# A change to a kernel

A Trainium2 kernel in raw Bass. Each change is traced through the code before it is run; then its result is given, and at the end why.

## The inputs

From the reference program:

~~~python
kernel_name = 'mk_vit_tower_cls_d2_tok_img1024_r4_761f64'
~~~

The reference program's inputs, by name, type and shape:

~~~text
x: float32 [16, 3, 96, 96]
cls_tok: float32 [1, 1, 256]
L0_tok_Wp: float32 [768, 256]
L0_tok_bp: float32 [256]
L0_tok_ln1_g: float32 [768]
L0_tok_ln1_b: float32 [768]
L0_tok_ln2_g: float32 [256]
L0_tok_ln2_b: float32 [256]
L0_attn_Wq: float32 [256, 256]
L0_attn_bq: float32 [256]
L0_attn_Wk: float32 [256, 256]
L0_attn_bk: float32 [256]
L0_attn_Wv: float32 [256, 256]
L0_attn_bv: float32 [256]
L0_attn_Wo: float32 [256, 256]
L0_attn_bo: float32 [256]
L0_ffn_centroids: float32 [8, 256]
L0_ffn_ln_g: float32 [8, 256]
L0_ffn_ln_b: float32 [8, 256]
L0_ffn_w1: float32 [8, 1024, 256]
L0_ffn_b1: float32 [8, 1024]
L0_ffn_w2: float32 [8, 256, 1024]
L0_ffn_b2: float32 [8, 256]
L1_attn_w_q: float32 [256, 256]
L1_attn_w_k: float32 [256, 256]
L1_attn_w_v: float32 [256, 256]
L1_attn_w_o: float32 [256, 256]
L1_ffn_router_w: float32 [256, 8]
L1_ffn_router_b: float32 [8]
L1_ffn_w1: float32 [8, 256, 2048]
L1_ffn_w2: float32 [8, 1024, 256]
~~~

## The kernel

This version passes the check below. Parts that the changes do not touch are left out, as marked.

~~~python
from contextlib import ExitStack
import numpy as np
import concourse.bass as bass
from concourse import mybir
P = 128
IMAGES, CHANNELS, SIDE, PATCH = 16, 3, 96, 16
GRID = SIDE // PATCH
SEQ = GRID * GRID + 1
TOKENS = IMAGES * SEQ
TILES = -(-TOKENS // P)
ROWS = TILES * P
D = 256
DC = D // P
PD = PATCH * PATCH * CHANNELS
PC = PD // P
HEADS, HD = 16, 16
PAIRS = IMAGES // 2
PW = 2 * SEQ
HALF = TOKENS // 2
QPAD = 64
EXPERTS, FF = 8, 1024
FC = FF // P
WIN = P
WINDOWS = (TOKENS - EXPERTS) // WIN + EXPERTS
MIN_WINDOWS = -(-TOKENS // WIN)
DUMP = WINDOWS * WIN
SLOTS = DUMP + P
EPS = 1e-5
SCALE = HD ** -0.5
NEG = -1e30
HALF_EVEN = 12582912.0
F32 = mybir.dt.float32
BF16 = mybir.dt.bfloat16
I32 = mybir.dt.int32
ALU = mybir.AluOpType
ACT = mybir.ActivationFunctionType
AX = mybir.AxisListType
def constant_columns():
    p = np.arange(P)[:, None]
    token = np.arange(ROWS).reshape(TILES, P).T
    inv_freq = 1.0 / 10000.0 ** (np.arange(0, HD, 2, dtype=np.float32) / HD)
    angle = np.outer(np.arange(SEQ, dtype=np.float32), inv_freq.astype(np.float32))
    freq = (np.arange(P) % HD) // 2
    sign = np.where(np.arange(P) % 2 == 0, -1.0, 1.0)[:, None]
    q = np.arange(P) % QPAD
    causal = np.where(np.arange(SEQ)[None, :] > q[:, None], NEG, 0.0)
    valid = (token < TOKENS)
    image = np.where(valid, token // SEQ, -1)
    is_patch = valid & (token % SEQ != 0)
    flat = np.arange(ROWS)
    tables = {
        "ident": np.eye(P),
        "minus_half": np.full((P, TILES), -0.5),
        "cos": np.cos(angle).T[freq],
        "sin": sign * np.sin(angle).T[freq],
        "causal": np.tile(causal, (1, 8)),
        "head4": ((p // HD) % 4 == np.arange(4)[None, :]),
        "head2": ((p // SEQ) == (np.arange(D)[None, :] // HD) % 2),
        "of_image": (image[:, :, None] == np.arange(IMAGES)).reshape(P, -1),
        "is_patch": is_patch,
        "valid": valid,
        "pad_slot": np.where(valid, 0, DUMP + token - TOKENS),
        "earlier": np.triu(np.ones((P, P)), 1),
        "ones": np.ones((P, P)),
        "first": np.broadcast_to(EXPERTS - np.arange(EXPERTS), (P, EXPERTS)),
        "full": np.broadcast_to(WIN * np.arange(TILES), (P, TILES)),
        "upto": np.broadcast_to(np.tril(np.ones((EXPERTS, EXPERTS))).reshape(-1), (P, EXPERTS * EXPERTS)),
        "window": np.broadcast_to(np.arange(WINDOWS + 1), (P, WINDOWS + 1)),
        "tiles_before": np.broadcast_to(np.tril(np.ones((TILES, TILES)), -1).reshape(-1), (P, TILES * TILES)),
    }
    row_tables = {
        "image_of": (flat // SEQ)[None, :] == np.arange(IMAGES)[:, None],
        "patch_row": np.pad(np.stack([(flat % SEQ == 0), (flat % SEQ != 0)]), ((0, IMAGES - 2), (0, 0))),
    }
    where, at = {}, 0
    for name, table in tables.items():
        where[name] = (at, at + table.shape[1])
        at += table.shape[1]
    join = lambda ts: np.concatenate([np.asarray(t, np.float32) for t in ts.values()], 1)
    return join(tables), join(row_tables), where
CONST, CONST_ROWS, CONST_AT = constant_columns()
CONST_FIRST = P + TILES
def vit_tower(nc, xp, cls_ln2b, Wp, ln1, bp, ln2_g, const, const_rows, wa0, ba0, wo0, bo0, cent, w1_0, w2_0, par_0, b2_0,
              wa1, router, router_b, w1_1, w2_1, out):
    with ExitStack() as ctx:
        def sb(name, shape, dt=F32):
            return ctx.enter_context(nc.sbuf_tensor(name, shape, dt))
        def sem(name):
            return ctx.enter_context(nc.semaphore(name))
        slots_in = nc.dram_tensor("slots_in", [SLOTS, D], F32)
        slots_out = nc.dram_tensor("slots_out", [SLOTS, D], F32)
        cst = sb("cst", [P, CONST.shape[1]])
        def table(name, rows=P):
            a, b = CONST_AT[name]
            return cst[0:rows, a:b]
        cst_rows = sb("cst_rows", CONST_ROWS.shape)
        image_of, patch_row = cst_rows[:, 0:ROWS], cst_rows[0:2, ROWS:2 * ROWS]
        ident = table("ident")
        identb = sb("identb", [P, P], BF16)
        causal_b = sb("causal_b", [P, 8 * SEQ], BF16)
        patches = sb("patches", [P, TILES, PD])
        wide = sb("wide", [P, IMAGES * D])
# ... lines 103 to 190 left out
        psum = ctx.enter_context(nc.psum_tensor("psum", [P, 8, 512], F32))
        block = None
        S = {}
        def s(name):
            if name not in S:
                S[name] = sem(name)
            return S[name]
        class Chain:
            def __init__(self, eng, name):
                self.eng, self.sem, self.n, self.base = eng, s(name), 0, 0
            def __call__(self, ins):
                ins.then_inc(self.sem, 1)
                self.n += 1
                self.eng.wait_ge(self.sem, self.base + self.n)
            def post(self, ins):
                ins.then_inc(self.sem, 1)
                self.n += 1
                return self.n
            def until(self, ticket):
                self.eng.wait_ge(self.sem, ticket)
            def loop(self, index, per):
                self.start, self.per = self.n, per
                self.base = index * per
            def again(self, offset):
                self.n = self.start + offset
            def end(self, count):
                self.base, self.n = 0, self.start + count
        for name in ("dve_own", "act_own", "pool_own"):
            s(name)
# ... lines 220 to 244 left out
        ZEROED = 32
# ... lines 246 to 263 left out
        EMBED_STAGES = ([("patch", 0), ("patch", 1), ("patch_norm", 0), ("patch", 2), ("patch_norm", 1), ("patch", 3),
# ... lines 265 to 267 left out
        POWERS_OF = {"patch": 0, "y": 1, "h": 2}
        NORMS = 3 * TILES
        EMBED_POWERS = [stage for stage in EMBED_STAGES if stage[0] in POWERS_OF]
# ... lines 271 to 275 left out
            def mean_of(kind, i):
                return mv3[:, POWERS_OF[kind], i, 0:1]
            def rstd_of(kind, i):
                return rstd3[:, POWERS_OF[kind], i:i + 1]
            def statistics(kind, i, src, groups=1):
                width = src.shape[-1] // groups
                for g in range(groups):
                    counted = do.post(nc.vector.bn_stats(stats[:, i, g, :], src[:, g * width:(g + 1) * width]))
                do.until(counted)
                do(nc.vector.bn_aggr(mv3[:, POWERS_OF[kind], i, :], stats[:, i, 0:groups, :]))
                nc.vector.tensor_scalar(veps3[:, POWERS_OF[kind], i:i + 1], mv3[:, POWERS_OF[kind], i, 1:2], EPS, None,
                                        ALU.add).then_inc(s("veps_ready"), 1)
            def power_done(kind, i):
                dve.wait_ge(s("rstd_ready"), EMBED_POWERS.index((kind, i)) + 1)
# ... lines 290 to 328 left out
        def embed_gpsimd(pool):
            pool.wait_ge(s("in_first"), 16)
            for n, (kind, i) in enumerate(EMBED_POWERS):
                k = POWERS_OF[kind]
                pool.wait_ge(s("veps_ready"), n + 1)
                nc.gpsimd.tensor_tensor(rstd3[:, k, i:i + 1], veps3[:, k, i:i + 1], table("minus_half")[:, 0:1],
                                        ALU.pow).then_inc(s("rstd_ready"), 1)
        def two_banks(c):
            b = 2 * (c % 2)
            return psum[:, b:b + 2, :].rearrange("p b n -> p (b n)")[:, 0:ROWS]
        def patch_banks(i):
            b = 2 * (i % 2)
            return psum[:, b:b + 2, :].rearrange("p b n -> p (b n)")[:, 0:PD]
        def tile_bank(i):
            return psum[:, i, 0:D]
        def embed_scalar(act, do):
# ... lines 345 to 347 left out
            act.wait_ge(s("in_first"), 16)
            nc.scalar.activation(identb[:], ident, ACT.Copy)
            for i in range(TILES):
                if i == 1:
# ... lines 352 to 357 left out
            act.wait_ge(s("in_const"), 32)
            nc.scalar.activation(causal_b[:], table("causal"), ACT.Copy).then_inc(s("identb_ready"), 1)
        def embed_tensor(pe):
            def turn(i):
                pe.wait_ge(s("patch_normed"), i + 1)
                if i >= 2:
                    pe.wait_ge(s("patchT"), i - 1)
                for c in range(PC):
                    last = nc.tensor.transpose(patch_banks(i)[:, c * P:(c + 1) * P], patches[:, i, c * P:(c + 1) * P], ident)
                last.then_inc(s("patchT_ps"), 1)
            def embed(i):
                pe.wait_ge(s("patchT"), i + 1)
                if i == 0:
                    pe.wait_ge(s("wpg_ready"), PC)
                if i >= 2:
                    pe.wait_ge(s("y_read"), i - 1)
                for c in range(PC):
                    last = nc.tensor.matmul(psum[:, 4 + i % 2, 0:D], patchT[:, c, i * P:(i + 1) * P], wpg_s[:, c, :],
                                            start=(c == 0), stop=(c == PC - 1))
                last.then_inc(s("y_ps"), 1)
            def row_constants(i):
                if i >= 2:
                    pe.wait_ge(s("h_made"), i - 1)
                nc.tensor.matmul(psum[:, 6 + i % 2, 0:D], patch_row[:, i * P:(i + 1) * P], cls_s[:],
                                 start=True, stop=True).then_inc(s("cls_ps"), 1)
            pe.wait_ge(s("in_first"), 16)
            turn(0)
            turn(1)
            pe.wait_ge(s("in_embed"), 32)
            pe.wait_ge(s("ln1b_ready"), PC)
            for c in range(PC):
                last = nc.tensor.matmul(psum[:, 7, 0:D], ln1b_s[:, c, :], wp_s[:, c, :], start=(c == 0), stop=(c == PC - 1))
            last.then_inc(s("bias_ps"), 1)
            embed(0)
            turn(2)
            pe.wait_ge(s("in_const"), 32)
            pe.wait_ge(s("in_rows"), 48)
            row_constants(0)
            pe.wait_ge(s("bias_row"), 1)
            row_constants(1)
            for i in range(1, TILES):
                embed(i)
                if i + 2 < TILES:
                    turn(i + 2)
                if i >= 2:
                    row_constants(i)
            turn_tensor(pe, x, "x_attn0", "turn_a0")
        def turn_tensor(pe, src, ready, tag):
            for i in range(TILES):
                pe.wait_ge(s(ready), i + 1)
                for c in range(DC):
                    last = nc.tensor.transpose(psum[:, i, c * P:(c + 1) * P], src[:, i, c * P:(c + 1) * P], ident)
                last.then_inc(s(tag + "_ps"), 1)
        def turn_scalar(act, dst, tag):
            for i in range(TILES):
                act.wait_ge(s(tag + "_ps"), i + 1)
                nc.scalar.activation(dst[:, :, i * P:(i + 1) * P], psum[:, i, 0:DC * P].rearrange("p (c n) -> p c n", n=P),
                                     ACT.Copy).then_inc(s(tag), 1)
        def bank(b, parts=P):
            return psum[0:parts, b, :]
        def reused(engine, semaphore, count):
            if not (isinstance(count, int) and count <= 0):
                engine.wait_ge(semaphore, count)
        def attention(layer):
            done = layer * PAIRS
            L = f"_a{layer}"
            src = xT if layer == 0 else xTb
            weights = wa0_s if layer == 0 else wq1_s
            Q, K, V = (0, 1, 4) if layer == 0 else (0, 1, 2)
            halves = range(2)
            values = [("v", V, c, half) for half in halves for c in range(DC)]
            def queries_keys(half):
                groups = (Q, Q + 2, K, K + 2) if layer == 0 else (Q, K)
                return [("qk", g, c, half) for c in range(DC) for g in groups]
            by_key = [("t", p) for p in range(PAIRS)]
            units = values + queries_keys(0) + by_key + queries_keys(1)
            def read_count(upto, kind):
                return sum(unit[0] == kind for unit in units[:upto + 1])
            def unit_psum(n, parts=P):
                return psum[0:parts, n % 8, :]
            def project_tensor(pe):
                for n, unit in enumerate(units):
                    if n >= 8:
                        kind = units[n - 8][0]
                        pe.wait_ge(s(f"{kind}_read" + L), read_count(n - 8, kind))
                    if unit[0] == "t":
                        p = unit[1]
                        pe.wait_ge(s("v_read" + L), DC * (p // (PAIRS // 2) + 1))
                        for j in range(2):
                            for c in range(DC):
                                last = nc.tensor.transpose(
                                    unit_psum(n, PW)[:, j * D + c * P:j * D + (c + 1) * P],
                                    vT[:, c, 2 * p + j, :, :].rearrange("p o k -> p (o k)"), ident)
                    else:
                        _, g, c, half = unit
                        for k in range(DC):
                            last = nc.tensor.matmul(unit_psum(n)[:, 0:HALF], weights[:, k, g, c * P:(c + 1) * P],
                                                    src[:, k, half * HALF:(half + 1) * HALF], start=(k == 0), stop=(k == DC - 1))
                    last.then_inc(s("unit" + L), 1)
            def values_twice(c, half):
                return vT[:, c, half * IMAGES // 2:(half + 1) * IMAGES // 2, :, :]
            def twice(tokens):
                return tokens.rearrange("p (i o k) -> p i o k", o=1, k=SEQ).to_broadcast([P, IMAGES // 2, 2, SEQ])
            def project_vector(dve):
                count = 0
                for n, unit in enumerate(units):
                    if unit[0] == "v" and layer == 1:
                        _, g, c, half = unit
                        dve.wait_ge(s("unit" + L), n + 1)
                        nc.vector.tensor_tensor(values_twice(c, half), twice(unit_psum(n)[:, 0:HALF]),
                                                twice(invT[:, half * HALF:(half + 1) * HALF]), ALU.mult).then_inc(s("v_read" + L), 1)
                    if unit[0] != "qk":
                        continue
                    _, g, c, half = unit
                    dve.wait_ge(s("unit" + L), n + 1)
                    if layer == 0:
                        turn, part = count // 2, count % 2
                        reused(dve, s("rotated"), turn - 1)
                        images = lambda a: a.rearrange("p (i k) -> p i k", k=SEQ)
                        nc.vector.scalar_tensor_tensor(
                            out=images(sc[:, turn % 2, part, :]), in0=images(unit_psum(n)[:, 0:HALF]), scalar=ba0_s[:, g, c:c + 1],
                            in1=table("sin" if part else "cos").rearrange("p (o k) -> p o k", o=1).to_broadcast([P, IMAGES // 2, SEQ]),
                            op0=ALU.add, op1=ALU.mult).then_inc(s("qk_read" + L), 1)
                    else:
                        dst = qr if g == Q else kr
                        nc.vector.tensor_tensor(dst[:, c, half * HALF:(half + 1) * HALF], unit_psum(n)[:, 0:HALF],
                                                invT[:, half * HALF:(half + 1) * HALF], ALU.mult).then_inc(s("qk_read" + L), 1)
                    count += 1
            def project_gpsimd(pool):
                if layer == 0:
# ... lines 488 to 498 left out
            def first_spreads(pool):
                pool.wait_ge(s("rotated") if layer == 0 else s("qk_read" + L), 2 * DC)
                spread_gpsimd(pool, 0, 0)
                spread_gpsimd(pool, 1, 1)
            def project_scalar(act):
                for n, unit in enumerate(units):
                    if unit[0] == "v" and layer == 0:
                        _, g, c, half = unit
                        act.wait_ge(s("unit" + L), n + 1)
                        nc.scalar.activation(values_twice(c, half), twice(unit_psum(n)[:, 0:HALF]), ACT.Identity,
                                             bias=ba0_s[:, 4, c:c + 1]).then_inc(s("v_read" + L), 1)
                    if unit[0] == "t":
                        p = unit[1]
                        act.wait_ge(s("unit" + L), n + 1)
                        nc.scalar.activation(vD[:, 2 * p:2 * p + 2, :], unit_psum(n, PW).rearrange("p (j d) -> p j d", d=D),
                                             ACT.Copy).then_inc(s("t_read" + L), 1)
            def scores_psum(buf):
                return psum[:, 2 * buf:2 * buf + 2, 0:8 * SEQ]
            def scores_tensor(pe, p, buf):
# ... lines 518 to 520 left out
                if layer == 1:
                    nc.tensor.matmul(bank(2 * buf)[:, 511:512], identb[:], identb[:, 0:1], start=True, stop=True)
                for c in range(DC):
                    columns = slice(c * 4 * SEQ, (c + 1) * 4 * SEQ)
                    for j in range(2):
                        rows = slice(64 * j, 64 * j + QPAD)
                        for r in range(2):
                            if layer == 0:
                                nc.tensor.matmul(bank(2 * buf + r)[rows, columns], identb[:, rows], causal_b[:, columns],
                                                 start=True, stop=False)
                            last = nc.tensor.matmul(bank(2 * buf + r)[rows, columns], qW[64 * r:64 * r + 64, buf, c, j, :],
                                                    kM[64 * r:64 * r + 64, buf, c, j, :, :].rearrange("p a k -> p (a k)"),
                                                    start=(layer == 1), stop=True)
                last.then_inc(s("sc_ps"), 1)
            def early(p):
                return isinstance(p, int) and p < 2
            def turn_probs_tensor(pe, p, buf):
                pe.wait_ge(s("exp"), done + p + 1)
                if not (isinstance(p, int) and p == 0):
                    pe.wait_ge(s("pT_ready"), done + p)
                for g in range(8):
                    last = nc.tensor.transpose(bank(4 + g // 4, PW)[:, (g % 4) * P:(g % 4 + 1) * P],
                                               prob[:, buf, 2 * g:2 * g + 2, :].rearrange("p a k -> p (a k)"), ident)
                last.then_inc(s("pT_ps"), 1)
            def output_tensor(pe, p, buf):
                pe.wait_ge(s("pT_ready"), done + p + 1)
                pe.wait_ge(s("vM_ready"), done + p + 1)
                dst = bank(6 + buf)
                for g in range(8):
                    r, c, hp = g // 4, (g // 2) % 2, g % 2
                    row = 64 * r + 32 * hp
                    for j in range(2):
                        nc.tensor.matmul(dst[row:row + 32, c * PW + j * SEQ:c * PW + (j + 1) * SEQ],
                                         vM[:, buf, j, c * P + row:c * P + row + 32],
                                         pT[:, buf, g, 64 * j:64 * j + SEQ], start=True, stop=True, tile_position=(0, row))
                    last = nc.tensor.matmul(dst[row:row + 32, (DC + c) * PW:(DC + c + 1) * PW], table("head2", PW)[:, 0:2 * HD],
                                            pT[:, buf, g, :].rearrange("p (j q) -> p j q", j=2)[:, :, 0:SEQ],
                                            start=True, stop=True, tile_position=(0, row))
                last.then_inc(s("o_ps"), 1)
            def tensor(pe):
                pe.wait_ge(s("identb_ready"), 1)
                project_tensor(pe)
# ... lines 563 to 574 left out
                def finish(i):
                    pe.wait_ge(s("o_read"), done + min(PAIRS, -(-(i + 1) * P // PW)))
                    if i == TILES - 1:
                        pe.wait_ge(s("pT_ready"), done + PAIRS)
                    for c in range(DC):
                        if layer == 0:
                            last = nc.tensor.matmul(tile_bank(i), oT[:, c, i * P:(i + 1) * P], wo0_s[:, c, :], start=(c == 0), stop=(c == DC - 1))
                        else:
                            last = nc.tensor.transpose(tile_bank(i)[:, c * P:(c + 1) * P], oT[:, c, i * P:(i + 1) * P], ident)
                    last.then_inc(s("finished" + L), 1)
                output_tensor(pe, PAIRS - 2, 0)
# ... lines 586 to 591 left out
            def softmax_vector(dve, p, buf):
                heads = lambda a: a.rearrange("p r (n k) -> p r n k", k=SEQ)
                dve.wait_ge(s("sc_ps"), done + p + 1)
                nc.vector.reduce_max(smax[:, buf], heads(scores_psum(buf)), AX.X).then_inc(s("smax"), 1)
                dve.wait_ge(s("smax"), done + p + 1)
                if not early(p):
                    dve.wait_ge(s("exp"), done + p - 1)
                nc.vector.tensor_tensor(heads(sc[:, buf]), heads(scores_psum(buf)),
                                        smax[:, buf].rearrange("p r (n o) -> p r n o", o=1).to_broadcast([P, 2, 8, SEQ]),
                                        ALU.subtract).then_inc(s("sc_read"), 1)
            def mask_values_vector(dve, p, buf):
                if not early(p):
                    dve.wait_ge(s("o_ps"), done + p - 1)
                nc.vector.tensor_tensor(vM[:, buf, :, :], vD[:, bass.ds(p * 2, 2), :],
                                        table("head2", PW).rearrange("p (o d) -> p o d", o=1).to_broadcast([PW, 2, D]),
                                        ALU.mult).then_inc(s("vM_ready"), 1)
            def output_vector(dve, p, buf):
                dve.wait_ge(s("o_ps"), done + p + 1)
                nc.vector.reciprocal(srec[:], bank(6 + buf)[:, DC * PW:2 * DC * PW]).then_inc(s("srec"), 1)
                dve.wait_ge(s("srec"), done + p + 1)
                dst = oT[:, :, bass.ds(p * PW, PW)]
                raw = bank(6 + buf)[:, 0:DC * PW].rearrange("p (c n) -> p c n", n=PW)
                rec = srec[:].rearrange("p (c n) -> p c n", n=PW)
                if layer == 0:
# ... lines 616 to 637 left out
            def spread_gpsimd(pool, p, buf):
                if not early(p):
                    pool.wait_ge(s("sc_ps"), done + p - 1)
                pair = lambda a: a[:, :, bass.ds(p * PW, PW)].rearrange("p c (j k) -> p c j k", k=SEQ)
                nc.gpsimd.tensor_copy(qW[:, buf, :, :, 0:SEQ], pair(qr))
                for c in range(DC):
                    last = nc.gpsimd.tensor_tensor(
                        kM[:, buf, c, :, :, :],
                        kr[:, c, bass.ds(p * PW, PW)].rearrange("p (j o k) -> p j o k", o=1, k=SEQ).to_broadcast([P, 2, 4, SEQ]),
                        table("head4").rearrange("p (o a u) -> p o a u", o=1, u=1).to_broadcast([P, 2, 4, SEQ]), ALU.mult)
                last.then_inc(s("kM_ready"), 1)
            def gpsimd(pool):
                project_gpsimd(pool)
                if layer == 1:
                    first_spreads(pool)
                pool.wait_ge(s("rotated") if layer == 0 else s("qk_read" + L), 4 * DC)
                with pool.Fori(1, PAIRS // 2) as u:
                    for b in range(2):
                        p = u * 2 + b
                        spread_gpsimd(pool, p, b)
            def scalar(act):
                def step(p, buf):
                    act.wait_ge(s("sc_read"), done + p + 1)
                    if not early(p):
                        act.wait_ge(s("pT_ps"), done + p - 1)
                    nc.scalar.activation(prob[:, buf].rearrange("p n k -> p (n k)"), sc[:, buf].rearrange("p r n -> p (r n)"), ACT.Exp,
                                         scale=SCALE if layer == 0 else qk_scale[:, 0:1]).then_inc(s("exp"), 1)
                    act.wait_ge(s("pT_ps"), done + p + 1)
                    if not early(p):
                        act.wait_ge(s("o_ps"), done + p - 1)
                    nc.scalar.activation(pT[:, buf], psum[0:PW, 4:6, :].rearrange("p b (g n) -> p (b g) n", n=P),
                                         ACT.Copy).then_inc(s("pT_ready"), 1)
# ... lines 670 to 672 left out
                with act.Fori(1, PAIRS // 2) as u:
                    for b in range(2):
                        step(u * 2 + b, b)
            return tensor, vector, gpsimd, scalar
        attn0 = attention(0)
        attn1 = attention(1)
        def moe(layer):
            L = f"_m{layer}"
# ... lines 681 to 683 left out
            HC = F1 // P
            def load_count(engine):
                return engine.value_load(winexp_i[0:1, WINDOWS + 1:WINDOWS + 2], min_val=MIN_WINDOWS, max_val=WINDOWS)
            def load_pairs(engine):
                return engine.value_load(winexp_i[0:1, WINDOWS + 2:WINDOWS + 3], min_val=-(-MIN_WINDOWS // 2), max_val=WINDOWS // 2)
            def load_seconds(engine):
                return engine.value_load(winexp_i[0:1, WINDOWS + 3:WINDOWS + 4], min_val=MIN_WINDOWS // 2, max_val=WINDOWS // 2)
            def windows(engine, body, before=None):
                engine.wait_ge(s("table" + L), 1)
                count = load_count(engine)
                pairs = load_pairs(engine)
                if before is not None:
                    before()
                body(0, 0)
                body(0, 1)
                with engine.Fori(1, pairs) as u:
                    body(u, 0)
                    with engine.If(u * 2 + 1 < count):
                        body(u, 1)
                return count
            def logits_tensor(pe):
                pe.wait_ge(s("in_moe0" if layer == 0 else "in_moe1"), 16 if layer == 0 else 32)
                for i in range(TILES):
                    pe.wait_ge(s("turned" + L), i + 1)
                    for c in range(DC):
                        last = nc.tensor.matmul(bank(7)[:, i * EXPERTS:(i + 1) * EXPERTS], xT[:, c, i * P:(i + 1) * P],
                                                logit_w[:, c, :], start=(c == 0), stop=(c == DC - 1))
                last.then_inc(s("logits" + L), 1)
                pe.wait_ge(s("hot" + L), 1)
                nc.tensor.matmul(bank(5)[:, 0:EXPERTS], table("earlier"), mine[:], start=True, stop=True)
                nc.tensor.matmul(bank(6)[:, 0:EXPERTS], table("ones"), mine[:], start=True, stop=True).then_inc(s("ranks" + L), 1)
            def route_vector(dve, do):
                T8 = [P, TILES, EXPERTS]
                per_expert = lambda a: a.rearrange("p (o e) -> p o e", o=1).to_broadcast(T8)
                per_row = lambda a: a.rearrange("p (t o) -> p t o", o=1).to_broadcast(T8)
                dve.wait_ge(s("logits" + L), 1)
                logits = bank(7)[:, 0:TILES * EXPERTS].rearrange("p (t e) -> p t e", e=EXPERTS)
                if layer == 0:
                    do(nc.vector.reduce_max(lmax[:], logits, AX.X))
# ... lines 723 to 751 left out
                c5 = cmp[:, 0:EXPERTS * TILES].rearrange("p (e t) -> p e t", t=TILES)
                do(nc.vector.tensor_tensor(c5, bank(6)[:, 0:EXPERTS].rearrange("p (e o) -> p e o", o=1).to_broadcast([P, EXPERTS, TILES]),
                                           table("full").rearrange("p (o t) -> p o t", o=1).to_broadcast([P, EXPERTS, TILES]), ALU.is_gt))
                ranked_in = do.post(nc.vector.tensor_tensor(rank[:], rank[:], per_expert(bank(5)[:, 0:EXPERTS]), ALU.add))
                do(nc.vector.reduce_sum(nwin[:], c5, AX.X))
                c8 = cmp[:, EXPERTS * TILES:EXPERTS * (TILES + EXPERTS)].rearrange("p (e f) -> p e f", f=EXPERTS)
# ... lines 758 to 768 left out
                do(nc.vector.tensor_tensor(cw, wend[:].rearrange("p (o e) -> p o e", o=1).to_broadcast([P, WINDOWS + 1, EXPERTS]),
                                           table("window").rearrange("p (w o) -> p w o", o=1).to_broadcast([P, WINDOWS + 1, EXPERTS]), ALU.is_le))
                do(nc.vector.reduce_sum(winexp[:, 0:WINDOWS + 1], cw, AX.X))
                clipped = do.post(nc.vector.tensor_scalar(winexp_i[:, 0:WINDOWS + 1], winexp[:, 0:WINDOWS + 1], float(EXPERTS - 1), None, ALU.min))
                count = wend[:, EXPERTS - 1:EXPERTS]
                do.post(nc.vector.tensor_copy(winexp_i[:, WINDOWS + 1:WINDOWS + 2], count))
                do(nc.vector.tensor_scalar(cmp[:, 0:1], count, 0.5, 0.25, ALU.mult, ALU.add))
                do(nc.vector.tensor_scalar(winexp[:, WINDOWS + 2:WINDOWS + 3], cmp[:, 0:1], HALF_EVEN, HALF_EVEN, ALU.add, ALU.subtract))
                do.post(nc.vector.tensor_copy(winexp_i[:, WINDOWS + 2:WINDOWS + 3], winexp[:, WINDOWS + 2:WINDOWS + 3]))
                nc.vector.tensor_tensor(winexp_i[:, WINDOWS + 3:WINDOWS + 4], count,
                                        winexp[:, WINDOWS + 2:WINDOWS + 3], ALU.subtract).then_inc(s("table" + L), 1)
                if layer == 0:
# ... lines 781 to 785 left out
            def route_scalar(act):
                act.wait_ge(s("gate_in" + L), 1)
                if layer == 0:
                    nc.scalar.activation(gate[:], gate[:], ACT.Exp, scale=-1.0).then_inc(s("gate_exp" + L), 1)
                    act.wait_ge(s("rstd_ready"), NORMS + 2)
                    for i in range(TILES):
                        nc.scalar.activation(xd[:, i, :], x[:, i, :], ACT.Copy, scale=rstd[:, i:i + 1]).then_inc(s("inner_normed"), 1)
                else:
                    nc.scalar.activation(lexp[:], lexp[:], ACT.Exp).then_inc(s("gate_exp" + L), 1)
            def dispatch_gpsimd(pool):
# ... lines 796 to 800 left out
                for i in range(TILES):
                    pool.indirect_dma_start(out=slots_in[:, :], out_offset=bass.IndirectOffsetOnAxis(ap=slot_i[:, i:i + 1], axis=0),
                                            in_=rows[:, i, :], in_offset=None).then_inc(s("dispatched" + L), 16)
                def store(u, b):
                    pool.wait_ge(s(f"z_ready{b}" + L), u + 1)
                    pool.dma_start(slots_out[bass.ds((u * 2 + b) * WIN, WIN), :], zw[:, b, :]).then_inc(s(f"z_stored{b}" + L), 16)
                windows(pool, store)
                pairs, seconds = load_pairs(pool), load_seconds(pool)
                pool.wait_ge(s("z_stored0" + L), pairs * 16)
# ... lines 810 to 815 left out
            def following(u, b):
                return (u, 1) if b == 0 else (u + 1, 0)
            def is_first(u):
                return isinstance(u, int) and u == 0
            def weights_sync(sp):
                def expert_of(u, b):
                    return sp.value_load(winexp_i[0:1, bass.ds(u * 2 + b, 1)], min_val=0, max_val=EXPERTS - 1)
                def load_rows(u, b):
                    if not is_first(u):
                        sp.wait_ge(s(f"xw_used{b}" + L), u)
                    sp.dma_start(xw[:, b, :], slots_in[bass.ds((u * 2 + b) * WIN, WIN), :]).then_inc(s(f"xw_in{b}" + L), 16)
                    if layer == 0:
                        e = expert_of(u, b)
                        if not is_first(u):
                            sp.wait_ge(s(f"xwT_ready{b}" + L), u)
                        sp.dma_start(par_s[:, b, 0:2 * DC], par_0[bass.ds(e, 1), :, 0:2 * DC].rearrange("e p n -> (e p) n")).then_inc(s(f"xw_in{b}" + L), 16)
                def load_w1(u, b, e):
                    if not is_first(u):
                        sp.wait_ge(s("hid_ps" + L), (u * 2 + b - 1) * FC)
                    sp.dma_start(w1_s[:, b, 0:DC * F1], w1[bass.ds(e, 1), :, :].rearrange("e p n -> (e p) n")).then_inc(s(f"w1_in{b}" + L), 16)
                def load_w2(u, b, e):
                    if not is_first(u):
                        sp.wait_ge(s(f"w2_used{b}" + L), u)
                    if layer == 0:
                        sp.dma_start(par_s[:, b, 2 * DC:], par_0[bass.ds(e, 1), :, 2 * DC:].rearrange("e p n -> (e p) n")).then_inc(s(f"b1_in{b}" + L), 16)
                    sp.dma_start(w2_s[:, b, :, :].rearrange("p f n -> p (f n)"), w2[bass.ds(e, 1), :, :].rearrange("e p n -> (e p) n")).then_inc(s(f"w2_in{b}" + L), 16)
                    if layer == 0:
                        if not is_first(u):
                            sp.wait_ge(s(f"z_ready{b}" + L), u)
                        sp.dma_start(b2_s[:, b, :], b2_0[bass.ds(e, 1), :].to_broadcast([P, D])).then_inc(s(f"b2_in{b}" + L), 16)
                def before():
                    e = expert_of(0, 0)
                    load_w1(0, 0, e)
                    load_w2(0, 0, e)
                    sp.wait_ge(s("dispatched" + L), 16 * TILES)
                    load_rows(0, 0)
                def load(u, b):
                    load_rows(*following(u, b))
                    if is_first(u) and b == 0:
                        return
                    e = expert_of(u, b)
                    load_w1(u, b, e)
                    load_w2(u, b, e)
                windows(sp, load, before)
            def turned_rows(b):
                return bank(7 * b)[:, 0:DC * P]
            ROWS_IN = 32 if layer == 0 else 16
            def expert_tensor(pe):
                def turn_rows(u, b):
                    pe.wait_ge(s(f"xw_in{b}" + L), u * ROWS_IN + ROWS_IN)
                    if not is_first(u):
                        pe.wait_ge(s(f"xwT_ready{b}" + L), u)
                    for c in range(DC):
                        last = nc.tensor.transpose(turned_rows(b)[:, c * P:(c + 1) * P], xw[:, b, c * P:(c + 1) * P], ident)
                    last.then_inc(s(f"xw_used{b}" + L), 1)
                def window(u, b):
                    w = u * 2 + b
                    pe.wait_ge(s(f"w1_in{b}" + L), u * 16 + 16)
                    pe.wait_ge(s(f"xwT_ready{b}" + L), u + 1)
                    w1v = w1_s[:, b, 0:DC * F1].rearrange("p (k f) -> p k f", f=F1)
                    for f in range(FC):
                        reused(pe, s("hid_ready" + L), w * FC + max(f - 3, 0))
                        for part in range(1 + layer):
                            for k in range(DC):
                                last = nc.tensor.matmul(bank(1 + f % 4)[:, part * WIN:(part + 1) * WIN],
                                                        w1v[:, k, part * FF + f * P:part * FF + (f + 1) * P], xwT[:, b, k, :],
                                                        start=(k == 0), stop=(k == DC - 1))
                        last.then_inc(s("hid_ps" + L), 1)
                    turn_rows(*following(u, b))
                    pe.wait_ge(s(f"w2_in{b}" + L), u * 16 + 16)
                    reused(pe, s(f"z_ready{b}" + L), u)
                    for f in range(FC):
                        pe.wait_ge(s("hid_ready" + L), w * FC + f + 1)
                        last = nc.tensor.matmul(bank(5 + b)[:, 0:D], hid[:, f, :], w2_s[:, b, f, :], start=(f == 0), stop=(f == FC - 1))
                    last.then_inc(s(f"w2_used{b}" + L), 1)
                windows(pe, window, lambda: turn_rows(0, 0))
            def expert_vector(dve, do):
                def rows_out(u, b):
                    dve.wait_ge(s(f"xw_used{b}" + L), u + 1)
                    if not is_first(u):
                        dve.wait_ge(s("hid_ps" + L), (u * 2 + b - 1) * FC)
                    turned = turned_rows(b).rearrange("p (c n) -> p c n", n=P)
                    if layer == 0:
                        dve.wait_ge(s(f"xw_in{b}" + L), u * ROWS_IN + ROWS_IN)
                        for c in range(DC):
                            last = nc.vector.tensor_scalar(xwT[:, b, c, :], turned[:, c, :], par_s[:, b, c:c + 1], par_s[:, b, DC + c:DC + c + 1],
                                                           ALU.mult, ALU.add)
                    else:
                        last = nc.vector.tensor_copy(xwT[:, b], turned)
                    last.then_inc(s(f"xwT_ready{b}" + L), 1)
                def window(u, b):
                    w = u * 2 + b
                    if layer == 1:
                        for f in range(FC):
                            dve.wait_ge(s("act_ready" + L), w * FC + f + 1)
                            nc.vector.tensor_tensor(hid[:, f, :], bank(1 + f % 4)[:, WIN:2 * WIN], act_a[:, f % 2, :],
                                                    ALU.mult).then_inc(s("hid_ready" + L), 1)
                    rows_out(*following(u, b))
                    dve.wait_ge(s(f"w2_used{b}" + L), u + 1)
                    reused(dve, s(f"z_stored{b}" + L), u * 16)
                    if layer == 0:
                        dve.wait_ge(s(f"b2_in{b}" + L), u * 16 + 16)
                        nc.vector.tensor_tensor(zw[:, b, :], bank(5 + b)[:, 0:D], b2_s[:, b, :], ALU.add).then_inc(s(f"z_ready{b}" + L), 1)
                    else:
                        nc.vector.tensor_copy(zw[:, b, :], bank(5 + b)[:, 0:D]).then_inc(s(f"z_ready{b}" + L), 1)
                windows(dve, window, lambda: rows_out(0, 0))
            def expert_scalar(act):
                def window(u, b):
                    w = u * 2 + b
                    if layer == 0:
                        act.wait_ge(s(f"b1_in{b}" + L), u * 16 + 16)
                    for f in range(FC):
                        act.wait_ge(s("hid_ps" + L), w * FC + f + 1)
                        src = bank(1 + f % 4)[:, 0:WIN]
                        if layer == 0:
                            if f == 0:
                                reused(act, s(f"w2_used{1 - b}" + L), u + b)
                            last = nc.scalar.activation(hid[:, f, :], src, ACT.Relu, bias=par_s[:, b, 2 * DC + f:2 * DC + f + 1])
                            last.then_inc(s("hid_ready" + L), 1)
                        else:
                            reused(act, s("hid_ready" + L), w * FC + max(f - 1, 0))
                            nc.scalar.activation(act_a[:, f % 2, :], src, ACT.Silu).then_inc(s("act_ready" + L), 1)
                windows(act, window)
            return logits_tensor, route_vector, route_scalar, dispatch_gpsimd, weights_sync, expert_tensor, expert_vector, expert_scalar
        moe0 = moe(0)
        moe1 = moe(1)
        def quant_weights_scalar(act):
            act.wait_ge(s("in_attn1"), 16)
            for g in range(4):
                last = nc.scalar.activation(z[:, g, :].rearrange("p (k n) -> p k n", k=DC)[:, :, 0:P], wa1_s[:, :, g, 0:P], ACT.Abs,
                                            accum_out=stat2[:, g, 0:1])
            return last
        def quant_weights_vector(dve, do):
            dve.wait_ge(s("in_attn1"), 16)
            ab = wscaleabs().rearrange("p (k g n) -> p k g n", k=DC, g=4)
            for g in range(4):
                do(nc.vector.tensor_reduce(wsum[:, g:g + 1], wa1_s[:, :, g, :], AX.XY, ALU.add, apply_absolute_value=True))
            nc.vector.tensor_copy(wscale[:], wsum[:]).then_inc(s("wsum_ready"), 1)
            dve.wait_ge(s("wsum_ps"), 1)
            do(nc.vector.tensor_scalar(wmean[:], bank(7)[:, 0:4], 1.0 / (D * D), 1e-5, ALU.mult, ALU.max))
            do(nc.vector.reciprocal(wscale[:], wmean[:]))
            do(nc.vector.tensor_tensor(qk_scale[:], wmean[:, 0:1], wmean[:, 1:2], ALU.mult))
# ... lines 958 to 966 left out
        def wscaleabs():
            return wide[:, 0:DC * 4 * D]
        def quant_weights_tensor(pe):
            pe.wait_ge(s("wsum_ready"), 1)
            nc.tensor.matmul(bank(7)[:, 0:4], table("ones"), wscale[:], start=True, stop=True).then_inc(s("wsum_ps"), 1)
        def quant_vector(dve, do, tile, tag, power, whole=None):
            if whole is not None:
# ... lines 974 to 977 left out
                dve.wait_ge(s("img_ps" + tag), 1)
                nc.vector.tensor_scalar(img[:, 1:2], bank(7)[0:IMAGES, 1:2], 1.0 / SEQ, None, ALU.mult).then_inc(s("img" + tag), 1)
            else:
                for i in range(TILES):
# ... lines 982 to 992 left out
                    extremes = do.post(nc.vector.tensor_reduce(low[:, i:i + 1], tile(i), AX.X, ALU.min))
                dve.wait_ge(s("img_ps" + tag), 1)
                do(nc.vector.tensor_scalar(img[:, 0:2], bank(7)[0:IMAGES, 0:2], 1.0 / SEQ, None, ALU.mult))
                do(nc.vector.tensor_tensor(img[:, 3:4], img[:, 0:1], img[:, 0:1], ALU.mult))
                nc.vector.tensor_tensor(img[:, 1:2], img[:, 1:2], img[:, 3:4], ALU.subtract).then_inc(s("img" + tag), 1)
            dve.wait_ge(s("tok_ps" + tag), 1)
            of_token = bank(7)[:, 8:8 + 2 * TILES].rearrange("p (t a) -> p t a", a=2)
            nc.vector.tensor_scalar(veps[:], of_token[:, :, 1], 0.0, EPS, ALU.max, ALU.add).then_inc(s("veps_ready"), 1)
            do.until(extremes)
            if whole is None:
                do(nc.vector.tensor_copy(tokstat[:, :, 0], of_token[:, :, 0]))
                do.post(nc.vector.tensor_tensor(high[:], high[:], tokstat[:, :, 0], ALU.subtract))
                do(nc.vector.tensor_tensor(low[:], tokstat[:, :, 0], low[:], ALU.subtract))
            else:
                do(nc.vector.tensor_scalar(low[:], low[:], -1.0, None, ALU.mult))
            do(nc.vector.tensor_tensor(high[:], high[:], low[:], ALU.max))
            dve.wait_ge(s("rstd_ready"), power)
            do(nc.vector.tensor_tensor(amax[:], high[:], rstd[:], ALU.mult))
            do(nc.vector.tensor_scalar(amax[:], amax[:], 1e-5, None, ALU.max))
            inverted = do.post(nc.vector.reciprocal(act_s[:], amax[:]))
            nc.vector.tensor_scalar(inv_s[:], amax[:], 1.0 / 127.0, None, ALU.mult).then_inc(s("inverse" + tag), 1)
            do.until(inverted)
            scaled = do.post(nc.vector.tensor_scalar(act_s[:], act_s[:], 127.0, None, ALU.mult))
            for i in range(TILES):
                if whole is None:
                    normed = do.post(nc.vector.tensor_scalar(z[:, i, :], tile(i), tokstat[:, i, 0:1], rstd[:, i:i + 1], ALU.subtract, ALU.mult))
                else:
                    normed = do.post(nc.vector.tensor_scalar(z[:, i, :], tile(i), rstd[:, i:i + 1], None, ALU.mult))
            do.until(scaled)
            first = normed - TILES + 1
            for i in range(TILES + 1):
                if i < TILES:
                    do.until(first + i)
                    rounded = do.post(nc.vector.tensor_scalar(z[:, i, :], z[:, i, :], act_s[:, i:i + 1], HALF_EVEN, ALU.mult, ALU.add))
                if i > 0:
                    do.until(rounded - 1 if i < TILES else rounded)
                    nc.vector.tensor_scalar(z[:, i - 1, :], z[:, i - 1, :], HALF_EVEN + 127.0, HALF_EVEN - 128.0,
                                            ALU.min, ALU.max).then_inc(s("rounded" + tag), 1)
        def quant_tensor(pe, tag):
            first = 1 if tag == "_x1" else 0
            pe.wait_ge(s("stat" + tag), 1)
            for i in range(TILES):
                last = nc.tensor.matmul(bank(7)[0:IMAGES, first:2], table("of_image")[:, i * IMAGES:(i + 1) * IMAGES], stat2[:, i, first:2],
                                        start=(i == 0), stop=(i == TILES - 1))
            last.then_inc(s("img_ps" + tag), 1)
            pe.wait_ge(s("img" + tag), 1)
            for i in range(TILES):
                last = nc.tensor.matmul(bank(7)[:, 8 + 2 * i + first:8 + 2 * i + 2], image_of[:, i * P:(i + 1) * P], img[:, first:2],
                                        start=True, stop=True)
            last.then_inc(s("tok_ps" + tag), 1)
            if tag == "_x1":
                pe.wait_ge(s("spread"), 1)
                for i in range(TILES):
                    last = nc.tensor.transpose(two_banks(0)[:, i * P:(i + 1) * P], spread[:, i, :], ident)
                last.then_inc(s("invT_ps"), 1)
            for i in range(TILES):
                pe.wait_ge(s("xq" + tag), i + 1)
                if i >= 2:
                    pe.wait_ge(s("xqT" + tag), i - 1)
                for c in range(DC):
                    last = nc.tensor.transpose(turned_bf16(i)[:, c * P:(c + 1) * P], xqb[:, i, c * P:(c + 1) * P], identb[:])
                last.then_inc(s("xqT_ps" + tag), 1)
        def turned_bf16(i):
            return psum[:, 5 + i % 2, :].bitcast(BF16)[:, 0:DC * P]
        def quant_scalar(act, tag):
            def whole_numbers(i):
                act.wait_ge(s("rounded" + tag), i + 1)
                nc.scalar.activation(xqb[:, i, :], z[:, i, :], ACT.Identity, bias=minus_half_even[:]).then_inc(s("xq" + tag), 1)
            def channel_major(i):
                act.wait_ge(s("xqT_ps" + tag), i + 1)
                nc.scalar.activation(xTb[:, :, i * P:(i + 1) * P], turned_bf16(i).rearrange("p (c n) -> p c n", n=P),
                                     ACT.Copy).then_inc(s("xqT" + tag), 1)
            if tag == "_x1":
                act.wait_ge(s("invT_ps"), 1)
                nc.scalar.activation(invT[:], two_banks(0), ACT.Copy).then_inc(s("invT_ready"), 1)
            whole_numbers(0)
            for i in range(1, TILES):
                whole_numbers(i)
                channel_major(i - 1)
            channel_major(TILES - 1)
        block = ctx.enter_context(nc.Block())
        @block.sync
        def _(sp):
            loads(sp)
            moe0[4](sp)
            moe1[4](sp)
            for i in range(TILES):
                n = min(P, TOKENS - i * P)
                sp.wait_ge(s("out_ready"), i + 1)
                sp.dma_start(out[i * P:i * P + n, :], h[0:n, i, :]).then_inc(s("out_stored"), 16)
            sp.wait_ge(s("out_stored"), 16 * TILES)
        @block.gpsimd
        def _(pool):
            powers = [NORMS]
            def power():
                pool.wait_ge(s("veps_ready"), powers[0] + 1)
                nc.gpsimd.tensor_tensor(rstd[:], veps[:], table("minus_half"), ALU.pow).then_inc(s("rstd_ready"), 1)
                powers[0] += 1
            embed_gpsimd(pool)
            pool.wait_ge(s("in_const"), 32)
            attn0[2](pool)
            power()
            power()
            moe0[3](pool)
            power()
            power()
            pool.wait_ge(s("inverse_x1"), 1)
            nc.gpsimd.tensor_copy(spread[:], inv_s[:].rearrange("p (t o) -> p t o", o=1).to_broadcast([P, TILES, P])).then_inc(s("spread"), 1)
            attn1[2](pool)
            power()
            power()
            moe1[3](pool)
        @block.scalar
        def _(act):
            do = Chain(act, "act_own")
            embed_scalar(act, do)
            turn_scalar(act, xT, "turn_a0")
            attn0[3](act)
            turn_scalar(act, xT, "turned_m0")
            moe0[2](act)
            moe0[7](act)
            quant_scalar(act, "_x1")
            attn1[3](act)
            quant_scalar(act, "_o1")
            turn_scalar(act, xT, "turned_m1")
            moe1[2](act)
            moe1[7](act)
        @block.tensor
        def _(pe):
            embed_tensor(pe)
# ... lines 1123 to 1128 left out
            moe0[5](pe)
            quant_tensor(pe, "_x1")
            pe.wait_ge(s("invT_ready"), 1)
            pe.wait_ge(s("xqT_x1"), TILES)
            attn1[0](pe)
            quant_tensor(pe, "_o1")
            for i in range(TILES):
                pe.wait_ge(s("xqT_o1"), i + 1)
                for c in range(DC):
                    last = nc.tensor.matmul(tile_bank(i), xTb[:, c, i * P:(i + 1) * P], wq1_s[:, c, 3, :], start=(c == 0), stop=(c == DC - 1))
                last.then_inc(s("y_attn1"), 1)
            turn_tensor(pe, x, "x_moe1", "turned_m1")
# ... lines 1141 to 1143 left out
        def _(dve):
# ... lines 1145 to 1147 left out
            def add_projection(i):
                dve.wait_ge(s("finished_a0"), i + 1)
                return nc.vector.tensor_tensor(h[:, i, :], tile_bank(i), h[:, i, :], ALU.add)
# ... lines 1151 to 1157 left out
            def add_expert(back):
                def add(i):
                    dve.wait_ge(s(f"z_back{i}"), back)
                    return nc.vector.scalar_tensor_tensor(out=h[:, i, :], in0=z[:, i, :], scalar=gate[:, i:i + 1], in1=h[:, i, :],
                                                          op0=ALU.mult, op1=ALU.add)
                return add
            norm_vector(dve, do, h, x, "x_attn1", NORMS + 3, add_expert(16))
            dve.wait_ge(s("x_attn1"), TILES)
            quant_vector(dve, do, lambda i: x[:, i, :], "_x1", NORMS + 4, whole=x[:])
            dve.wait_ge(s("invT_ready"), 1)
            attn1[1](dve, do)
            quant_vector(dve, do, tile_bank, "_o1", NORMS + 5)
            do(nc.vector.tensor_scalar(rsmall[:], inv_s[:], wmean[:, 3:4], None, ALU.mult))
            def add_projection1(i):
                dve.wait_ge(s("y_attn1"), i + 1)
                return nc.vector.scalar_tensor_tensor(out=h[:, i, :], in0=tile_bank(i), scalar=rsmall[:, i:i + 1], in1=h[:, i, :],
                                                      op0=ALU.mult, op1=ALU.add)
# ... lines 1175 to 1181 left out
def kernel(**inputs):
# ... lines 1183 to 1185 left out
    def rows(w):
        return w.reshape(w.shape[0] // P, P, *w.shape[1:]).swapaxes(0, 1)
    def col(v):
        return v.reshape(-1, P).T
# ... lines 1190 to 1198 left out
    f2 = a["L1_ffn_w2"].reshape(EXPERTS, FC, P, D).transpose(0, 2, 1, 3)
    by_expert = lambda v: v.reshape(EXPERTS, -1, P).transpose(0, 2, 1)
    arrays = {
        "xp": rows(xp),
# ... lines 1203 to 1226 left out
    for name, array in arrays.items():
        array = np.ascontiguousarray(array)
        arrays[name] = array
        args[name] = nc.dram_tensor(name, array.shape, mybir.dt.from_np(array.dtype), kind="ExternalInput").ap()
    out = nc.dram_tensor("out", (TOKENS, D), F32, kind="ExternalOutput").ap()
# ... lines 1232 to 1235 left out
~~~

## The check

Each version is built for the chip and then run in the instruction-level simulator with its race detector on. The run must end, and the outputs must be finite and agree with the reference within bounds. A version can fail by a data race, a semaphore race, a deadlock, NaN or inf, wrong values, a read of memory that it has not written, or a refusal by the build. The simulator fills memory that was never written with NaN and refuses most reads of bytes that still belong to an earlier tile.

## Change 1, to the kernel above

~~~diff
--- before.py
+++ after.py
@@ -28,6 +28,7 @@
 EPS = 1e-5
 SCALE = HD ** -0.5
 NEG = -1e30
+WARM_MATMULS = 16
 HALF_EVEN = 12582912.0
 F32 = mybir.dt.float32
 BF16 = mybir.dt.bfloat16
@@ -418,6 +419,9 @@
         def reused(engine, semaphore, count):
             if not (isinstance(count, int) and count <= 0):
                 engine.wait_ge(semaphore, count)
+        def keep_warm(pe, b, count):
+            for _ in range(count):
+                nc.tensor.matmul(bank(b)[:, 0:8 * SEQ], identb[:], causal_b[:], start=True, stop=True)
         def attention(layer):
             done = layer * PAIRS
             L = f"_a{layer}"
@@ -888,7 +892,12 @@
                         pe.wait_ge(s("hid_ready" + L), w * FC + f + 1)
                         last = nc.tensor.matmul(bank(5 + b)[:, 0:D], hid[:, f, :], w2_s[:, b, f, :], start=(f == 0), stop=(f == FC - 1))
                     last.then_inc(s(f"w2_used{b}" + L), 1)
-                windows(pe, window, lambda: turn_rows(0, 0))
+                def before():
+                    pe.wait_ge(s("w2_in0" + L), 16)
+                    keep_warm(pe, 6, WARM_MATMULS)
+                    turn_rows(0, 0)
+                    keep_warm(pe, 6, 4)
+                windows(pe, window, before)
             def expert_vector(dve, do):
                 def rows_out(u, b):
                     dve.wait_ge(s(f"xw_used{b}" + L), u + 1)
@@ -1045,6 +1054,7 @@
                 for i in range(TILES):
                     last = nc.tensor.transpose(two_banks(0)[:, i * P:(i + 1) * P], spread[:, i, :], ident)
                 last.then_inc(s("invT_ps"), 1)
+                keep_warm(pe, 4, WARM_MATMULS)
             for i in range(TILES):
                 pe.wait_ge(s("xq" + tag), i + 1)
                 if i >= 2:
@@ -1052,6 +1062,8 @@
                 for c in range(DC):
                     last = nc.tensor.transpose(turned_bf16(i)[:, c * P:(c + 1) * P], xqb[:, i, c * P:(c + 1) * P], identb[:])
                 last.then_inc(s("xqT_ps" + tag), 1)
+                if tag == "_x1":
+                    keep_warm(pe, 4, 2)
         def turned_bf16(i):
             return psum[:, 5 + i % 2, :].bitcast(BF16)[:, 0:DC * P]
         def quant_scalar(act, tag):
~~~

### Trace

1. Hunks in order.
 - A module constant `WARM_MATMULS = 16`.
 - A helper `keep_warm(pe, b, count)`: matmuls from `identb` and `causal_b` into `bank(b)[:, 0:8 * SEQ]`, with start and stop both True.
 - `expert_tensor`, both layers: `before` replaces the lambda. It waits for `w2_in0` to reach 16, issues 16 matmuls into bank 6, runs `turn_rows(0, 0)`, then issues 4 more into bank 6.
 - `quant_tensor`, tag `_x1`: 16 matmuls into bank 4 after `invT_ps`.
 - `quant_tensor`, tag `_x1`: 2 matmuls into bank 4 after each tile's transposes. No increment is added anywhere.

2. Names and shapes. `keep_warm` is defined in `vit_tower` beside `reused`, after `bank`, so the closures `expert_tensor` and `quant_tensor` reach it. SEQ = 6*6+1 = 37, so 8*SEQ = 296. `causal_b` is [128, 296] BF16, `identb` is [128, 128] BF16, and the output is [128, 296] fp32, 1184 bytes of one 2048-byte bank. A moving width of 296 is below 512. Both operands are in SBUF with 128 partitions starting at 0, and the output is PSUM fp32. The pair is already used as `identb[:, rows], causal_b[:, columns]` in slices; full width breaks none of the limits that the Trainium skill gives for a matmul output. The operands are legal.

3. Who writes `identb` and `causal_b`? ACT does, in `embed_scalar`: `nc.scalar.activation(identb[:], ident, ACT.Copy)`, and later the causal copy with `.then_inc(s("identb_ready"), 1)`. PE waits `pe.wait_ge(s("identb_ready"), 1)` at the head of the attention `tensor`, which in layer 0 precedes the experts and `quant_tensor`. ScalarE's queue is strict FIFO, and the increment hangs on the later copy. No printed line writes either buffer again. Lines 103 to 190 are left out, so an alias there is not visible. The written-before-read question closes on `identb_ready`.

4. Values: `NEG` is -1e30, finite in bf16. A column of the product is the identity times the mask: one term of -1e30 or 0, the rest ±0. No NaN or inf arises, even if something looks at the result.

5. Bank 6 in `before`: what was its last foreign access? `logits_tensor` writes bank 6 with `table("ones")` and increments `ranks`. DVE reads it in the `c5` comparison, through `do(...)`, which increments `dve_own` and makes DVE wait for that same instruction. Much later DVE increments `table` on the write to `winexp_i[:, WINDOWS + 3:WINDOWS + 4]`. In `windows`, PE runs `engine.wait_ge(s("table" + L), 1)` before `before()`. So the read of bank 6 has completed before the first warm matmul. The `bank(5)` read was only posted, but bank 5 is not written by the new lines.

6. Does anything read bank 6 while the 16 + 4 matmuls run? DVE's `rows_out(0, 0)` reads `turned_rows(0)`, bank 0. ACT's first window reads `bank(1 + f % 4)`, banks 1 to 4, and only after `hid_ps`. DVE's z read for b = 1 uses bank 6, but waits for `w2_used1` to reach 1, which PE raises at the end of `window(0, 1)`. The tail of `route_vector` after `table` (lines 781 to 785) is left out and cannot be judged. No printed access overlaps.

7. Could the stale -1e30 in bank 6 enter a z result? `window(0, 1)` writes `bank(5 + b)[:, 0:D]` with `start=(f == 0)`, and the Trainium skill's PSUM page says such a matmul clears the written bits of the bank and overwrites. Columns 0:256 are replaced. Columns 256:296 are not read by z. No accumulation group is open in bank 6 at that time: `ranks` was one matmul with stop, and z for b = 1 begins later. Window (0,0) accumulates in bank 5, a separate zero region.

8. The new wait `pe.wait_ge(s("w2_in0" + L), 16)`: can it hang? SP passes `table`, then its own `before` runs `load_w1(0, 0, e)` and `load_w2(0, 0, e)`. With u = 0, `is_first` skips the waits on `hid_ps`, `w2_used0` and `z_ready0`, so the DMA goes out without any PE progress. Only after that does SP wait for `dispatched`, which comes from the pool and needs no expert PE work. For layer 1, SP must first finish its layer 0 loop; those waits are on `xw_used`, `hid_ps`, `w2_used`, `xwT_ready` and `z_ready` of `_m0`, raised by windows that PE, DVE and ACT completed earlier. There is no cycle.

9. Can that wait be met by a mixture of increments? `w2_in0` gets 16 from one DMA; `par_s` goes to `b1_in0` and `b2_s` to `b2_in0`. The next load on it is `load_w2(1, 0, e)`, which waits for `w2_used0` to reach 1, raised at the end of PE's window (0,0), after this wait. So exactly one DMA can supply the 16. `window(0, 0)` still waits the same value again, already met.

10. Bank 4 at the first `keep_warm` of `quant_tensor`: last foreign reader? Layer 0 experts use `bank(1 + f % 4)`, so f = 3 and f = 7 use bank 4, read by ACT's Relu with `hid_ready`. In each window PE waits for `hid_ready` to reach `w * FC + f + 1`; at f = 7 that is w*8+8, so ACT's last read of bank 4 is complete before PE leaves the window. This holds for the final window whether b is 0 or 1, since each executed window waits for itself.

11. Readers of bank 4 during `_x1`: DVE's `quant_vector` reads bank 7 only, as `tile` is `x[:, i, :]` in SBUF. ACT reads `two_banks(0)`, banks 0 and 1, and `turned_bf16(i)`, banks 5 and 6 (i = 0 to 4 gives 5, 6, 5, 6, 5). The warm matmuls touch bank 4 alone, so no bank is shared with another engine. The `_o1` call, where DVE does read `tile_bank(4)`, skips both additions: the first sits under `if tag == "_x1":`, the second has its own test.

12. After `_x1`, attention 1 begins. TILES is 5, so bank 4 was warmed 16 + 10 times. Unit 4 projects into `psum[:, 4, :]` with `start=(k == 0)`, overwriting columns 0:HALF = 0:296, exactly those warmed. TensorE matmuls start and complete in program order by the Trainium skill, so the warm writes land first. The DVE reader waits for `unit_a1`.

13. Do the insertions separate an increment from its producer? `last` is assigned inside the loops and `keep_warm` returns nothing, so `last.then_inc(s("invT_ps"), 1)` and `xqT_ps` keep their original transposes and precede the warm work. `turn_rows(0, 0)` still increments `xw_used0` on its own transpose.

14. Weighing: no fault was found. The riskiest access is the first write of bank 6 in `before`, against DVE's `c5` read; `wait_ge(s("table" + L), 1)` together with the waited `do` chain orders it. The remaining doubt is the unseen tail of `route_vector` and an unseen alias of `causal_b`. The forecast is that the version passes.

Verdict before the run: it passes the check (chance of passing: 95 in 100).

### Result

The version passed the check.

## Why change 1 passed

A near version failed with a semaphore race:

~~~text
SemaphoreRace: PE (I-1983) waits for semaphore $123 dispatched_m0 >= 48, which can be met by Pool (I-628) (incremented it to 16), Pool (I-631) (incremented it to 32), Pool (I-634) (incremented it to 48) and also by Pool (I-634) (incremented it to 48), Pool (I-637) (incremented it to 64), Pool (I-640) (incremented it to 80): on hardware the wait may pass after either.
~~~

From that version to this one:

~~~diff
--- before.py
+++ after.py
@@ -894,7 +894,8 @@
                     last.then_inc(s(f"w2_used{b}" + L), 1)
                 def before():
-                    pe.wait_ge(s("dispatched" + L), 16 * (TILES - 2))
+                    pe.wait_ge(s("w2_in0" + L), 16)
                     keep_warm(pe, 6, WARM_MATMULS)
                     turn_rows(0, 0)
+                    keep_warm(pe, 6, 4)
                 windows(pe, window, before)
             def expert_vector(dve, do):
~~~

The easiest place to break was the new wait at the head of `before`, since only one set of increments may be able to meet it. `pe.wait_ge(s("w2_in0" + L), 16)` has one such set. Only the `w2_s` load increments that semaphore, 16 per DMA, and the next load into slot 0 is held by `sp.wait_ge(s(f"w2_used{b}" + L), u)`, which PE raises only after window (0, 0).

The near version waited on `pe.wait_ge(s("dispatched" + L), 16 * (TILES - 2))`, with TILES = 5, so 48. Five scatter DMAs add 16 each to that semaphore, 80 in all. The message says 48 can be met by I-628, I-631 and I-634 or also by I-634, I-637 and I-640. The deciding rule is the checker's, stated in the message: a wait that different increments can meet is refused. The Trainium skill's DMA page agrees that a shared count below the full sum does not say which transfer landed. SP's own wait, `16 * TILES`, needs all five and is sound.

The early wait guarded no data, since `turn_rows` has its own `xw_in0` wait. On a chip it would likely only shift the warm matmuls' timing (not run).

Bank 6 is safe too: the `c5` read completes through `do(...)` before DVE raises `table`, which PE waits for in `windows`.

The trace in hindsight. Step 9 decided it: one DMA supplies the 16 on `w2_in0`, and the next load waits for `w2_used0`, which is the property the near version's wait lacked. Step 8 closed the deadlock side, as SP issues that load before its `dispatched` wait. Steps 5 to 7 and 10 to 12 closed the bank reuse; 16 + 10 warm matmuls on bank 4 recounts to 26.

Step 3 rested on the left-out lines for the place where PE calls layer 0's attention, step 6 on the tail of `route_vector`, and step 11 on the left-out parts of `quant_vector`. The pass settles those doubts for the simulator only.

To carry over. When a change adds a wait on a DMA semaphore, list every DMA that can increment it before the waiter moves on, leave out those ordered after the increments that the wait counts, and check that the awaited count is the sum of the rest rather than a part that several subsets could reach.
